# A change to a kernel

A Trainium2 kernel in raw Bass. Each change is traced through the code before it is run; then its result is given, and at the end why.

## The inputs

From the reference program:

~~~python
kernel_name = 'mk_conv_seq_d2_conv_nchw512_r2_3fd8e4'
~~~

The reference program's inputs, by name, type and shape:

~~~text
x: float32 [2, 256, 48, 48]
L0_conv_Wq: float32 [256, 256]
L0_conv_bq: float32 [256]
L0_conv_Wk: float32 [256, 256]
L0_conv_bk: float32 [256]
L0_conv_Wv: float32 [256, 256]
L0_conv_bv: float32 [256]
L0_conv_Wo: float32 [256, 256]
L0_conv_bo: float32 [256]
L0_conv_W1: float32 [1024, 256]
L0_conv_b1: float32 [1024]
L0_conv_g1: float32 [1024]
L0_conv_be1: float32 [1024]
L0_conv_W2: float32 [256, 1024]
L0_conv_b2: float32 [256]
L0_conv_g2: float32 [256]
L0_conv_be2: float32 [256]
L1_conv_g: float32 [1, 256, 1, 1]
L1_conv_w_qkv: float32 [768, 256]
L1_conv_w_out: float32 [256, 256]
L1_conv_b_out: float32 [256]
~~~

## The kernel

This version passes the check below. Parts that the changes do not touch are left out, as marked.

~~~python
from contextlib import ExitStack
import numpy as np
import concourse.bass as bass
from concourse import mybir
F32 = mybir.dt.float32
F32R = mybir.dt.float32r
I32 = mybir.dt.int32
ALU = mybir.AluOpType
ACT = mybir.ActivationFunctionType
AX = mybir.AxisListType
P = 128
B, C, N = 2, 256, 48 * 48
KC = C // P
HEADS, D = 8, 32
# ... lines 15 to 19 left out
BANK = 512
PAIR = 2 * P
PAIRS = N // PAIR
MCH = N // P
PRE = 6
PCOLS = N // PRE
PM = PCOLS // P
# ... lines 27 to 37 left out
NTG = len(TGROUPS)
def cols(start, n):
    return slice(start, start + n) if isinstance(start, int) else bass.ds(start, n)
class Tally:
    semaphore = None
def wait_alone(engine, semaphore, value):
    engine.wait_ge(semaphore, value)
    engine.sem_inc(Tally.semaphore, 1)
def constants(nc, ctx):
    sb = lambda name, shape, dt=F32: ctx.enter_context(nc.sbuf_tensor(name, shape, dt))
    k = {
        "ident": sb("ident", [P, P]),
        "ones": sb("ones", [P, P]),
        "ones_r": sb("ones_r", [P, P], F32R),
        "add_up": sb("add_up", [P, D]),
# ... lines 53 to 56 left out
    Tally.semaphore = ctx.enter_context(nc.semaphore("waits_alone"))
    with nc.Block() as block:
# ... lines 59 to 66 left out
        def _(dve):
            dve.memset(k["ones"][:, :], 1.0)
            dve.memset(k["ones_r"][:, :].bitcast(F32), 1.0)
            for quadrant in range(4):
                rows = slice(D * quadrant, D * quadrant + D)
# ... lines 72 to 74 left out
            for quadrant in range(4):
                rows = slice(D * quadrant, D * quadrant + D)
                dve.tensor_copy(k["add_up"][rows, :], k["ident"][rows, rows])
    return k
def over_steps(engine, step):
    with engine.Fori(0, HEADS) as h:
        for b in range(B):
            head = h * B + b
            with engine.Fori(0, PRE // 2) as half:
                for r in range(2):
                    step(head * PAIRS + half * 2 + r, half * 2 + r, (b + r) % 2, h, b, head)
            for i in range(PRE, PAIRS):
                step(head * PAIRS + i, i, (b + i) % 2, h, b, head)
class BankUses:
    def __init__(self, plain, preparing, before):
        self.plain, self.preparing, self.before = plain, preparing, before
        self.head = PRE * preparing + (PAIRS - PRE) * plain
    def __call__(self, head, i):
        if isinstance(i, int) and i >= PRE:
            return head * self.head + self.before + PRE * self.preparing + (i - PRE) * self.plain
        return head * self.head + self.before + i * self.preparing
def load_projections(sync, w_s, drams, h, loaded):
    for t, w in zip(w_s, drams):
# ... lines 98 to 107 stand in the diff
        self.k_raw, self.k_part = sb("k_raw", [P, PCOLS]), sb("k_part", [P, PCOLS], F32R)
        self.q_raw, self.q_part = sb("q_raw", [P, PAIR]), sb("q_part", [P, PAIR], F32R)
        self.k_stack = [sb(f"k_stack{n}", [P, N], F32R) for n in range(2)]
        self.q_stack = [sb(f"q_stack{n}", [P, PAIR], F32R) for n in range(2)]
        self.v_cols = sb("v_cols", [D, PCOLS])
        self.o_head = [sb(f"o_head{n}", [D, N]) for n in range(2)]
        self.bank = ctx.enter_context(nc.psum_tensor(name + "bank", [P, BANK], F32))
        self.x_loaded, self.bias_loaded = sem("x_loaded"), sem("bias_loaded")
        self.wq_loaded, self.wkv_loaded = sem("wq_loaded"), sem("wkv_loaded")
        self.buffers_set = sem("buffers_set")
        self.bank_filled, self.bank_kept = sem("bank_filled"), sem("bank_kept")
        self.k_stack_ready, self.q_stack_ready = sem("k_stack_ready"), sem("q_stack_ready")
        self.o_ready, self.o_stored = sem("o_ready"), sem("o_stored")
        self.pool_order = sem("pool_order")
# ... lines 122 to 124 left out
        if biases:
            sync.wait_ge(self.buffers_set, 1)
            for t, src in zip((self.bq_s, self.bk_s, self.bv_s), biases):
                for r in range(t.shape[0] // D):
                    sync.dma_start(t[D * r:D * r + D, 0:HEADS],
                                   src).then_inc(self.bias_loaded, 16)
    def load_and_store(self, sync, w_q, w_k, w_v, ao, wait_written):
# ... lines 132 to 144 stand in the diff
            per_head(h, h + 1)
        per_head(HEADS - 1, HEADS - 1)
        sync.wait_ge(self.o_stored, 32 + 16 * HEAD_STEPS)
    def bank_free(self, pe, use):
        if not (isinstance(use, int) and use == 0):
            wait_alone(pe, self.bank_kept, use)
    def project(self, pe, use, out, weights, b, col, n):
        self.bank_free(pe, use)
        for kc in range(KC):
            last = pe.matmul(out, weights[:, kc, :], self.xs[:, kc, b, cols(col, n)],
                             start=kc == 0, stop=kc == KC - 1)
        last.then_inc(self.bank_filled, 1)
    def project_q(self, pe, use, b, i):
        self.project(pe, use, self.bank[:, 0:PAIR], self.wq_s, b, i * PAIR, PAIR)
    def project_k(self, pe, use, b, c):
        self.project(pe, use, self.bank[:, 0:PCOLS], self.wk_s, b, c * PCOLS, PCOLS)
    def project_v(self, pe, use, b, c):
        self.project(pe, use, self.bank[0:D, 0:PCOLS], self.wv_s, b, c * PCOLS, PCOLS)
    def turn_v(self, pe, use):
        self.bank_free(pe, use)
        for m in range(PM):
            last = pe.transpose(self.bank[:, D * m:D * m + D], self.v_cols[:, P * m:P * m + P],
                                self.cst["ident"][0:D, 0:D])
        last.then_inc(self.bank_filled, 1)
    def keep(self, act, use, out, rows, n, bias):
        wait_alone(act, self.bank_filled, use + 1)
        act.activation(out, self.bank[0:rows, 0:n], ACT.Identity, bias=bias).then_inc(self.bank_kept, 1)
    def keep_q(self, act, use, h, pairs_before):
        if not (isinstance(pairs_before, int) and pairs_before == 0):
            act.wait_ge(self.q_stack_ready, pairs_before)
        self.keep(act, use, self.q_raw[:, :], P, PAIR, self.bq_s[:, cols(h, 1)])
    def keep_k(self, act, use, h, chunks_before):
        if not (isinstance(chunks_before, int) and chunks_before == 0):
            act.wait_ge(self.k_stack_ready, chunks_before)
        self.keep(act, use, self.k_raw[:, :], P, PCOLS, self.bk_s[:, cols(h, 1)])
    def keep_v(self, act, use, h):
        self.keep(act, use, self.v_cols[:, :], D, PCOLS, self.bv_s[:, cols(h, 1)])
    def split(self, pool, raw, low, part, out, order, done):
        pool.tensor_scalar(part, raw, 0.0, low[:, 0:1], ALU.add, ALU.mult).then_inc(self.pool_order, 1)
        pool.wait_ge(self.pool_order, order)
        pool.tensor_tensor(out, raw, part.bitcast(F32), ALU.subtract).then_inc(done, 1)
    def split_k(self, pool, use, b, c, order):
        wait_alone(pool, self.bank_kept, use + 1)
        self.split(pool, self.k_raw[:, :], self.cst["k_low"], self.k_part[:, :],
                   self.k_stack[b][:, cols(c * PCOLS, PCOLS)], order, self.k_stack_ready)
    def split_q(self, pool, use, parity, order):
        wait_alone(pool, self.bank_kept, use + 1)
        self.split(pool, self.q_raw[:, :], self.cst["q_low"], self.q_part[:, :],
                   self.q_stack[parity][:, :], order, self.q_stack_ready)
def attention_top(nc, cst, xs, x, w_q, w_k, w_v, b_q, b_k, b_v, ao):
    ctx = ExitStack()
    with ctx:
# ... lines 197 to 203 stand in the diff
        probs_t = [sb(f"probs_t{n}", [P, MCH, P]) for n in range(2)]
        scratch = sb("scratch", [P, N])
        top8 = sb("top8", [P, 2, CHUNKS + 1, 8])
        cand = sb("cand", [P, 2, CAND])
        best = sb("best", [P, 2, TOPK])
        missed = sb("missed", [P, 2])
        flag, flag_t, flags = sb("flag", [P, D]), sb("flag_t", [P, D]), sb("flags", [1, P])
# ... lines 211 to 214 left out
        sums, one_by_sum = sb("sums", [P, 2]), sb("one_by_sum", [P, 2])
        diagonal = [sb(f"diagonal{n}", [P, P]) for n in range(2)]
        parts = sb("parts", [P, PAIR])
        ps_s = ctx.enter_context(nc.psum_tensor("a_ps_s", [P, 5 * BANK], F32))
        ps_t = [ctx.enter_context(nc.psum_tensor(f"a_ps_t{n}", [P, BANK], F32)) for n in range(2)]
        scores_done, scores_kept = sem("scores_done"), sem("scores_kept")
        kth_ready = sem("kth_ready")
        penalty_ready, masked_ready, probs_ready = sem("penalty_ready"), sem("masked_ready"), sem("probs_ready")
        turned, turned_kept = sem("turned"), sem("turned_kept")
        diagonal_ready = sem("diagonal_ready")
        v_projected, v_cols_kept, v_turned, v_kept = (sem("v_projected"), sem("v_cols_kept"), sem("v_turned"),
                                                      sem("v_kept"))
        tops_taken, dve_order = sem("tops_taken"), sem("dve_order")
        block = ctx.enter_context(nc.Block())
        @block.sync
        def _(sync):
            for b in range(B):
                for kc in range(KC):
                    sync.dma_start(xs[:, kc, b, :], x[b, kc * P:kc * P + P, :]).then_inc(sh.x_loaded, 16)
            sh.load_first(sync, w_q, w_k, w_v, (b_q, b_k, b_v))
            sh.load_and_store(sync, w_q, w_k, w_v, ao,
                              lambda head: sync.wait_ge(sh.bank_kept, uses(head, PAIRS)))
        @block.tensor
        def _(pe):
            def score(tile, u, parity, b, first=False):
                if not first:
                    pe.wait_ge(scores_kept, tile)
                for c, n in SCOLS:
                    last = pe.matmul(ps_s[:, c:c + n], sh.q_stack[parity][:, P * u:P * u + P],
                                     sh.k_stack[b][:, c:c + n], start=True, stop=True)
                last.then_inc(scores_done, 1)
            def turn(u, g):
                m0, n = TGROUPS[g]
                bank = ps_t[(NTG * u + g) % 2]
# ... lines 249 to 251 left out
                last.then_inc(turned, 1)
            def weigh(tile, u, g, b):
                pe.wait_ge(turned_kept, tile * NTG + g + 1)
                m0, n = TGROUPS[g]
                for m in range(m0, m0 + n):
                    rows = slice(D * (m % 4), D * (m % 4) + D)
                    last = pe.matmul(sh.bank[rows, P * u:P * u + P], v_s[b][:, m, :], probs_t[u][:, m, :],
                                     start=m < 4, stop=m + 4 >= MCH)
                return last
            pe.wait_ge(sh.x_loaded, 16 * B * KC)
            def project_v(b, c):
                for kc in range(KC):
                    last = pe.matmul(ps_t[0][0:D, 0:PCOLS], sh.wv_s[:, kc, :], xs[:, kc, b, cols(c * PCOLS, PCOLS)],
                                     start=kc == 0, stop=kc == KC - 1)
                last.then_inc(v_projected, 1)
            def turn_v(n):
                wait_alone(pe, v_cols_kept, n + 1)
                for m in range(PM):
                    last = pe.transpose(ps_t[1][:, D * m:D * m + D], sh.v_cols[:, P * m:P * m + P],
                                        cst["ident"][0:D, 0:D])
                last.then_inc(v_turned, 1)
# ... lines 273 to 281 left out
            pe.wait_ge(sh.k_stack_ready, PRE)
            for n in range(2):
                pe.wait_ge(sh.q_stack_ready, n + 1)
                for u in range(2):
                    score(2 * n + u, u, n, 0, first=n + u == 0)
            pe.wait_ge(sh.q_stack_ready, 3)
            score(4, 0, 0, 0)
            def step(pair, i, parity, h, b, head):
                use = uses(head, i)
                tail = isinstance(i, int)
# ... lines 292 to 311 left out
                for g in range(NTG):
# ... lines 313 to 315 left out
                    if g == 3:
                        if tail and i + 3 == PAIRS:
                            pe.wait_ge(sh.k_stack_ready, (head + 2) * PRE)
                        pe.wait_ge(sh.q_stack_ready, pair + 4)
# ... lines 320 to 327 left out
                last.then_inc(sh.bank_filled, 1)
                sh.bank_free(pe, use + 1)
                pe.matmul(sh.bank[0:D, 0:PAIR], cst["add_up"][:, :], parts[:, :], start=True,
                          stop=True).then_inc(sh.bank_filled, 1)
            over_steps(pe, step)
        @block.scalar
        def _(act):
            def keep_v_cols(h, n):
                wait_alone(act, v_projected, n + 1)
                act.activation(sh.v_cols[:, :], ps_t[0][0:D, 0:PCOLS], ACT.Identity,
                               bias=sh.bv_s[:, cols(h, 1)]).then_inc(v_cols_kept, 1)
            def keep_v(b, c, n):
                wait_alone(act, v_turned, n + 1)
                act.activation(v_s[b][:, cols(c * PM, PM), :],
                               ps_t[1][:, 0:PM * D].rearrange("p (m d) -> p m d", d=D),
                               ACT.Copy).then_inc(v_kept, 1)
            def keep_scores(tile, n):
                act.wait_ge(scores_done, tile + 1)
                act.activation(scores[n][:, :], ps_s[:, 0:N], ACT.Copy).then_inc(scores_kept, 1)
# ... lines 347 to 355 left out
            def exponentials(tile, u, parity):
                act.wait_ge(masked_ready, tile + 1)
                act.activation(probs[u][:, :], probs[u][:, :], ACT.Exp, scale=SCALE,
                               bias=minus_max[parity][:, u:u + 1], accum_out=sums[:, u:u + 1]
                               ).then_inc(probs_ready, 1)
            def keep_turned(tile, u, g):
                m0, n = TGROUPS[g]
                act.wait_ge(turned, tile * NTG + g + 1)
                act.activation(probs_t[u][:, m0:m0 + n, :],
                               ps_t[(NTG * u + g) % 2][:, 0:n * P].rearrange("p (m q) -> p m q", q=P),
                               ACT.Copy).then_inc(turned_kept, 1)
# ... lines 367 to 372 left out
            def step(pair, i, parity, h, b, head):
                use = uses(head, i)
                tail = isinstance(i, int)
# ... lines 376 to 397 left out
                act.wait_ge(sh.bank_filled, use + 1)
                act.activation(parts[:, :], sh.bank[:, 0:PAIR], ACT.Copy).then_inc(sh.bank_kept, 1)
                penalty(1, 1 - parity)
                wait_alone(act, sh.o_stored, 16 * (head + 1))
                wait_alone(act, sh.bank_filled, use + 2)
                act.activation(sh.o_head[b][:, cols(i * PAIR, PAIR)], sh.bank[0:D, 0:PAIR],
                               ACT.Copy).then_inc(sh.bank_kept, 1)
            over_steps(act, step)
        @block.gpsimd
        def _(pool):
# ... lines 408 to 413 left out
            def step(pair, i, parity, h, b, head):
                use = uses(head, i)
                tail = isinstance(i, int)
                splits = PRE + 3 + head * (PAIRS + PRE) + (PRE + i if tail else i * 2)
# ... lines 418 to 427 left out
        def _(dve):
# ... lines 429 to 443 left out
            def diagonals(u):
                dve.tensor_scalar(diagonal[u][:, :], cst["ident"][:, :], one_by_sum[:, u:u + 1], None,
                                  ALU.mult).then_inc(diagonal_ready, 1)
# ... lines 447 to 549 left out
def mlp(nc, cst, xs, ao, x1, w_o, b_o, w_1, b_1, g_1, be_1, w_2, b_2, g_2, be_2, g_rms):
    CW = BANK
    NCH = B * N // CW
    ctx = ExitStack()
    with ctx:
        sb = lambda name, shape, dt=F32: ctx.enter_context(nc.sbuf_tensor("m_" + name, shape, dt))
        sem = lambda name: ctx.enter_context(nc.semaphore("m_" + name))
# ... lines 557 to 570 left out
        first_ao_loaded, ao_loaded = sem("first_ao_loaded"), sem("ao_loaded")
        w1_loaded, w2_loaded, vec_loaded = sem("w1_loaded"), sem("w2_loaded"), sem("vec_loaded")
        proj_done, o_ready = sem("proj_done"), sem("o_ready")
        hid_done, hid_kept = sem("hid_done"), sem("hid_kept")
        var1_ready, dev1_ready, bn1_ready, bn_order = (sem("var1_ready"), sem("dev1_ready"), sem("bn1_ready"),
                                                       sem("bn_order"))
        relu_done, y_done, y_kept = sem("relu_done"), sem("y_done"), sem("y_kept")
        var2_ready, dev2_ready, bn2_ready = sem("var2_ready"), sem("dev2_ready"), sem("bn2_ready")
        y_scaled, x1_ready, x1_stored = sem("y_scaled"), sem("x1_ready"), sem("x1_stored")
        squares_ready, sums_done, norm_ready = sem("squares_ready"), sem("sums_done"), sem("norm_ready")
        xn_order, xn_ready = sem("xn_order"), sem("xn_ready")
# ... lines 582 to 605 left out
        def _(pe):
            def project(c):
                pe.wait_ge(o_ready, c)
# ... lines 609 to 613 left out
            def hidden(c):
                pe.wait_ge(o_ready, c + 1)
# ... lines 616 to 651 left out
        def _(act):
            act.sem_inc(hid_kept, 4)
            act.sem_inc(y_kept, KC)
            act.sem_inc(norm_ready, 1)
            act.wait_ge(vec_loaded, 16 * 8)
            with act.Fori(0, NCH) as c:
                for mt in range(MT):
                    act.wait_ge(hid_done, c * MT + mt + 1)
                    act.activation(hid[:, c, mt, :], ps_h[mt % 4][:, :], ACT.Identity,
                                   bias=vec["b_1"][:, mt:mt + 1]).then_inc(hid_kept, 1)
# ... lines 662 to 668 left out
            def keep_y(c):
                for oc in range(KC):
                    act.wait_ge(y_done, c * KC + KC)
                    act.activation(hid[:, c, oc, :], ps_o[:, oc, :], ACT.Identity,
                                   bias=vec["b_2"][:, oc:oc + 1]).then_inc(y_kept, 1)
# ... lines 674 to 693 left out
        def _(dve):
            def residual(c):
# ... lines 696 to 700 left out
                last.then_inc(o_ready, 1)
# ... lines 702 to 706 left out
            def batchnorm(blocks, stats, mean, gamma, beta, scale, shift, var_ready, dev_ready, ready, order):
# ... lines 708 to 710 left out
                dve.wait_ge(bn_order, order + 1)
                dve.tensor_scalar(mean[:, :, 1], mean[:, :, 1], BN_EPS, None, ALU.add).then_inc(var_ready, 1)
                dve.wait_ge(dev_ready, 1)
                dve.reciprocal(scale[:, :], mean[:, :, 1]).then_inc(bn_order, 1)
                dve.wait_ge(bn_order, order + 2)
                dve.tensor_tensor(scale[:, :], scale[:, :], gamma[:, :], ALU.mult).then_inc(bn_order, 1)
                dve.wait_ge(bn_order, order + 3)
                dve.tensor_tensor(shift[:, :], mean[:, :, 0], scale[:, :], ALU.mult).then_inc(bn_order, 1)
                dve.wait_ge(bn_order, order + 4)
                dve.tensor_tensor(shift[:, :], beta[:, :], shift[:, :], ALU.subtract).then_inc(ready, 1)
# ... lines 721 to 729 left out
            with dve.Fori(0, NCH) as c:
                for oc in range(KC):
                    dve.wait_ge(y_kept, c * KC + oc + 1 + KC)
                    dve.bn_stats(stats2[:, oc, cols(c * 6, 6)], hid[:, c, oc, :]).then_inc(xn_order, 1)
# ... lines 734 to 736 left out
            with dve.Fori(0, NCH) as c:
                dve.wait_ge(y_scaled, c + 1)
                dve.tensor_tensor(hid[:, c, 0:KC, :], hid[:, c, 0:KC, :], xf[:, :, cols(c * CW, CW)],
                                  ALU.add).then_inc(x1_ready, 1)
            base = NCH * KC
            with dve.Fori(0, NCH) as c:
# ... lines 743 to 746 left out
                dve.reciprocal(norm, norm).then_inc(xn_order, 1)
                dve.wait_ge(xn_order, base + c * 2 + 2)
                for kc in range(KC):
                    dve.scalar_tensor_tensor(xf[:, kc, cols(c * CW, CW)], hid[:, c, kc, :],
                                             vec["g_rms"][:, kc:kc + 1], norm, ALU.mult, ALU.mult)
            xn = xf[:, :, :]
            dve.drain()
            dve.tensor_scalar(xn, xn, float(C) ** 0.5, None, ALU.mult).then_inc(xn_ready, 1)
            dve.wait_ge(xn_ready, 1)
def attention_full(nc, cst, xs, w_q, w_k, w_v, ao):
    ctx = ExitStack()
    with ctx:
# ... lines 759 to 787 stand in the diff
                if not first:
                    pe.wait_ge(max_ready, tile)
                for c, n in SCOLS:
                    last = pe.matmul(ps_s[:, c:c + n], sh.q_stack[parity][:, P * u:P * u + P],
                                     sh.k_stack[b][:, c:c + n], start=True, stop=True)
                last.then_inc(scores_done, 1)
            def shifted(pair, g, parity, b):
                bank = ps_t[(parity + g) % 2]
                if g == 0:
                    pe.wait_ge(diagonal_ready, pair + 1)
                pe.wait_ge(expo_ready, pair * GROUPS + g + 1)
                for m in range(PER):
                    block_of_k = sh.k_stack[b][:, P * (PER * g + m):P * (PER * g + m) + P]
# ... lines 801 to 813 stand in the diff
                sh.project_v(pe, 3 * c + 1, 0, c)
                sh.turn_v(pe, 3 * c + 2)
            pe.wait_ge(sh.wq_loaded, 64)
            for n in range(2):
                sh.project_q(pe, 3 * PRE + n, 0, n)
            pe.wait_ge(sh.k_stack_ready, PRE)
# ... lines 820 to 874 stand in the diff
                               ACT.Exp, scale=SCALE).then_inc(expo_ready, 1)
            act.wait_ge(sh.buffers_set, 1)
# ... lines 877 to 961 stand in the diff
            def diagonals(pair, parity):
                dve.wait_ge(max_ready, 2 * pair + 2)
                for u in range(2):
                    last = dve.tensor_scalar(minus_max[parity][:, P * u:P * u + P], cst["ident"][:, :],
# ... lines 966 to 993 stand in the diff
    CHB = N // CW
    ctx = ExitStack()
    with ctx:
        sb = lambda name, shape, dt=F32: ctx.enter_context(nc.sbuf_tensor("o_" + name, shape, dt))
        sem = lambda name: ctx.enter_context(nc.semaphore("o_" + name))
        w, bias = sb("w", [P, KC, C]), sb("bias", [P, KC])
        a, y = sb("a", [P, KC, B * N]), sb("y", [P, KC, B * N])
        ps = ctx.enter_context(nc.psum_tensor("o_ps", [P, KC, BANK], F32))
        w_loaded, a_loaded = sem("w_loaded"), [sem(f"a_loaded{b}") for b in range(B)]
        proj_done, added, stored = sem("proj_done"), sem("added"), sem("stored")
        block = ctx.enter_context(nc.Block())
        @block.sync
        def _(sync):
            sync.dma_start(w[:, :, :], w_out.rearrange("(k p) o -> p k o", p=P)).then_inc(w_loaded, 16)
            sync.dma_start(bias[:, :], b_out).then_inc(w_loaded, 16)
            for b in range(B):
                for kc in range(KC):
                    for t, src in ((a, ao), (y, x1)):
                        sync.dma_start(t[:, kc, b * N:b * N + N],
# ... lines 1013 to 1029 stand in the diff
                                             a[:, kc, cols(c * CW + b * N, CW)], start=kc == 0, stop=kc == KC - 1)
                    last.then_inc(proj_done, 1)
        @block.vector
        def _(dve):
            dve.wait_ge(w_loaded, 32)
            for b in range(B):
                dve.wait_ge(a_loaded[b], 64)
                with dve.Fori(0, CHB) as c:
                    dve.wait_ge(proj_done, c + b * CHB + 1)
                    for oc in range(KC):
                        y_c = y[:, oc, cols(c * CW + b * N, CW)]
                        last = dve.scalar_tensor_tensor(y_c, ps[:, oc, 0:CW], bias[:, oc:oc + 1], y_c,
                                                        ALU.add, ALU.add)
                    last.then_inc(added, 1)
def build(nc, t, out, stop=None):
    ao0 = nc.dram_tensor("ao0", [C, B * N], F32).ap()
    x1 = nc.dram_tensor("x1", [C, B * N], F32).ap()
    ao1 = nc.dram_tensor("ao1", [C, B * N], F32).ap()
    ctx = ExitStack()
    with ctx:
        xs = ctx.enter_context(nc.sbuf_tensor("xs", [P, KC, B, N], F32))
        cst = constants(nc, ctx)
# ... lines 1052 to 1058 left out
def per_partition(v, rows=P):
# ... lines 1060 to 1087 left out
~~~

## The check

Each version is built for the chip and then run in the instruction-level simulator with its race detector on. The run must end, and the outputs must be finite and agree with the reference within bounds. A version can fail by a data race, a semaphore race, a deadlock, NaN or inf, wrong values, a read of memory that it has not written, or a refusal by the build. The simulator fills memory that was never written with NaN and refuses most reads of bytes that still belong to an earlier tile. The race detector takes semaphore waits and drains, with what follows from them, as order. Queue order serves between TensorE's matmuls and transposes, except in the row-tile case below; on another engine it does not order a compute instruction's write after an earlier compute instruction's read, whatever the distance. It also counts as data races, when nothing orders them, two engines on one PSUM bank and 32-partition quadrant, reads included; two matmuls from different row tiles of one tiling mode into one bank and quadrant; and two Pool instructions in which different Q7 cores both read or both write the same 16 partitions, the cores being counted from each operand's start partition. A wait on an engine's compute instruction covers its earlier compute instructions. Most reads of SBUF or PSUM bytes last written under another tensor's name are refused, padding included.

## Change 1, to the kernel above

~~~diff
--- before.py
+++ after.py
@@ -98,10 +98,10 @@
         for r in range(t.shape[2] // D):
             sync.dma_start(t[:, :, D * r:D * r + D], w[h]).then_inc(loaded, 16)
 class Shared:
-    def __init__(self, nc, ctx, cst, xs, name, ahead, uses):
+    def __init__(self, nc, ctx, cst, xs, name, ahead, uses, q_use):
         sb = lambda n, shape, dt=F32: ctx.enter_context(nc.sbuf_tensor(name + n, shape, dt))
         sem = lambda n: ctx.enter_context(nc.semaphore(name + n))
-        self.cst, self.xs, self.uses = cst, xs, uses
+        self.cst, self.xs, self.uses, self.q_use = cst, xs, uses, q_use
         self.ahead = ahead
         self.wq_s, self.wk_s, self.wv_s = sb("wq", [P, KC, 4 * D]), sb("wk", [P, KC, 4 * D]), sb("wv", [P, KC, D])
         self.bq_s, self.bk_s, self.bv_s = sb("bq", [P, HEADS + 1]), sb("bk", [P, HEADS + 1]), sb("bv", [D, HEADS + 1])
@@ -132,13 +132,14 @@
         sync.sem_inc(self.o_stored, 32)
         def store(h, b):
             wait_written(h * B + b)
+            wait_alone(sync, self.o_stored, 32 + (h * B + b) * 16)
             sync.dma_start(ao.rearrange("(h d) n -> h d n", d=D)[h, :, b * N:b * N + N],
                            self.o_head[b][:, :]).then_inc(self.o_stored, 16)
         def per_head(h, h_next):
             sync.wait_ge(self.bank_filled, self.uses(h * B, PRE))
             load_projections(sync, (self.wk_s, self.wv_s), (w_k, w_v), h_next, self.wkv_loaded)
             store(h, 0)
-            sync.wait_ge(self.bank_filled, self.uses(h * B + 1, PAIRS - self.ahead - 1) + 1)
+            sync.wait_ge(self.bank_filled, self.uses(h * B + 1, PAIRS - self.ahead - 1) + self.q_use + 1)
             load_projections(sync, (self.wq_s,), (w_q,), h_next, self.wq_loaded)
             store(h, 1)
         with sync.Fori(0, HEADS - 1) as h:
@@ -197,7 +198,7 @@
         sb = lambda name, shape, dt=F32: ctx.enter_context(nc.sbuf_tensor("a_" + name, shape, dt))
         sem = lambda name: ctx.enter_context(nc.semaphore("a_" + name))
         uses = BankUses(plain=3, preparing=4, before=PRE + 3)
-        sh = Shared(nc, ctx, cst, xs, "a_", 3, uses)
+        sh = Shared(nc, ctx, cst, xs, "a_", 3, uses, 0)
         v_s = [sb(f"v{n}", [P, MCH, D]) for n in range(2)]
         scores = [sb(f"scores{n}", [P, N]) for n in range(4)]
         probs = [sb(f"probs{n}", [P, N]) for n in range(2)]
@@ -759,29 +760,30 @@
         sb = lambda name, shape, dt=F32: ctx.enter_context(nc.sbuf_tensor("b_" + name, shape, dt))
         sem = lambda name: ctx.enter_context(nc.semaphore("b_" + name))
         GROUPS, PER = MCH // 2, 2
-        uses = BankUses(plain=2, preparing=5, before=3 * PRE + 2)
-        sh = Shared(nc, ctx, cst, xs, "b_", 2, uses)
-        v_raw = sb("v_raw", [P, PM, D])
-        v_stack = [sb(f"v_stack{n}", [P, MCH, 3 * D], F32R) for n in range(2)]
+        ADDED_BY_POOL = 5
+        uses = BankUses(plain=3, preparing=6, before=3 * PRE + 3)
+        sh = Shared(nc, ctx, cst, xs, "b_", 3, uses, 2)
+        v_s = [sb(f"v{n}", [P, MCH, D]) for n in range(2)]
         expo = [sb(f"expo{n}", [P, MCH, PAIR]) for n in range(2)]
-        high, low = sb("high", [P, MCH, PAIR], F32R), sb("low", [P, MCH, PAIR], F32R)
+        pool_sum = [sb(f"pool_sum{n}", [P, PER, PAIR]) for n in range(2)]
+        dve_sum = [sb(f"dve_sum{n}", [P, PER, PAIR]) for n in range(2)]
         row_max = sb("row_max", [P, 2])
         minus_max = [sb(f"minus_max{n}", [P, PAIR], F32R) for n in range(2)]
-        av_high, av_low, av_sum = sb("av_high", [D, PAIR]), sb("av_low", [D, PAIR]), sb("av_sum", [D, PAIR])
-        rden = sb("rden", [D, PAIR])
+        parts = sb("parts", [P, 2, PAIR])
+        whole = sb("whole", [D, 2, PAIR])
+        one_by_sum = sb("one_by_sum", [D, PAIR])
         ps_s = ctx.enter_context(nc.psum_tensor("b_ps_s", [P, 5 * BANK], F32))
         ps_t = [ctx.enter_context(nc.psum_tensor(f"b_ps_t{n}", [P, PER, PAIR], F32)) for n in range(2)]
         scores_done, max_ready, diagonal_ready = sem("scores_done"), sem("max_ready"), sem("diagonal_ready")
         shifted_done, expo_ready = sem("shifted_done"), sem("expo_ready")
-        high_ready, low_ready = sem("high_ready"), sem("low_ready")
-        v_split = sem("v_split")
-        rden_ready = sem("rden_ready")
+        pool_added, dve_added = sem("pool_added"), sem("dve_added")
+        one_by_sum_ready = sem("one_by_sum_ready")
         block = ctx.enter_context(nc.Block())
         @block.sync
         def _(sync):
             sh.load_first(sync, w_q, w_k, w_v, None)
             sh.load_and_store(sync, w_q, w_k, w_v, ao,
-                              lambda head: sync.wait_ge(sh.o_ready, (head + 1) * PAIRS))
+                              lambda head: sync.wait_ge(sh.o_ready, (head + 1) * PAIRS + 1))
         @block.tensor
         def _(pe):
             def score(tile, u, parity, b, first=False):
@@ -801,13 +803,22 @@
                     pe.matmul(bank[:, m, :], cst["ones_r"][:, :], minus_max[parity][:, :], start=True, stop=False)
                     last = pe.matmul(bank[:, m, :], block_of_k, sh.q_stack[parity][:, :], start=False, stop=True)
                 last.then_inc(shifted_done, 1)
-            def weigh(pair, g, b):
-                pe.wait_ge(low_ready, pair * GROUPS + g + 1)
-                for m in range(PER * g, PER * g + PER):
-                    for part in (high, low):
-                        last = pe.matmul(sh.bank[0:3 * D, 0:PAIR], v_stack[b][:, m, :], part[:, m, :],
-                                         start=m == 0 and part is high, stop=m == MCH - 1 and part is low)
-                return last
+            def weigh(pair, groups, parity, b):
+                for g in groups:
+                    pe.wait_ge(expo_ready, pair * GROUPS + g + 3)
+                    for m in range(PER * g, PER * g + PER):
+                        rows = slice(D * (m % 4), D * (m % 4) + D)
+                        pe.matmul(sh.bank[rows, 0:PAIR], v_s[b][:, m, :], expo[parity][:, m, :],
+                                  start=m < 4, stop=m + 4 >= MCH)
+            def add_up_keys(pair, parity):
+                pe.wait_ge(pool_added, (pair + 1) * (ADDED_BY_POOL - 1))
+                pe.wait_ge(dve_added, (pair + 1) * (GROUPS - ADDED_BY_POOL - 1))
+                for n, t in enumerate((pool_sum[parity], dve_sum[parity])):
+                    for m in range(PER):
+                        quadrant = PER * n + m
+                        last = pe.matmul(sh.bank[D * quadrant:D * quadrant + D, PAIR:2 * PAIR],
+                                         cst["ones"][:, 0:D], t[:, m, :], start=True, stop=True)
+                last.then_inc(sh.bank_filled, 1)
             pe.wait_ge(sh.wkv_loaded, 80)
             for c in range(PRE):
                 sh.project_k(pe, 3 * c, 0, c)
@@ -820,55 +831,63 @@
             pe.wait_ge(sh.q_stack_ready, 1)
             for u in range(2):
                 score(u, u, 0, 0, first=u == 0)
-            for g in range(2):
+            sh.project_q(pe, 3 * PRE + 2, 0, 2)
+            pe.wait_ge(sh.q_stack_ready, 2)
+            for g in range(GROUPS):
                 shifted(0, g, 0, 0)
+                if g in (1, 5):
+                    score(2 + g // 5, g // 5, 1, 0)
             def step(pair, i, parity, h, b, head):
                 use = uses(head, i)
                 tail = isinstance(i, int)
-                last_step = tail and i == PAIRS - 1
-                next_b = 1 - b if last_step else b
+                b_1 = 1 - b if tail and i + 1 >= PAIRS else b
+                b_2 = 1 - b if tail and i + 2 >= PAIRS else b
+                next_shifted = lambda g: shifted(pair + 1, g, 1 - parity, b_1)
+                sh.bank_free(pe, use)
+                weigh(pair, range(0, 3), parity, b)
+                next_shifted(0)
+                weigh(pair, range(3, 6), parity, b)
+                next_shifted(1)
+                weigh(pair, range(6, 9), parity, b)
+                add_up_keys(pair, parity)
                 if tail and i + 2 == PAIRS:
+                    pe.wait_ge(sh.k_stack_ready, (head + 2) * PRE)
+                pe.wait_ge(sh.q_stack_ready, pair + 3)
+                score(2 * pair + 4, 0, parity, b_2)
+                next_shifted(2)
+                sh.bank_free(pe, use + 1)
+                pe.matmul(sh.bank[0:D, :], cst["add_up"][:, :], parts[:, :, :], start=True,
+                          stop=True).then_inc(sh.bank_filled, 1)
+                next_shifted(3)
+                if tail and i + 3 == PAIRS:
                     pe.wait_ge(sh.wq_loaded, 64 * (h + b + 1))
-                if tail and i + 2 >= PAIRS:
-                    sh.project_q(pe, use, 1 - b, i + 2 - PAIRS)
+                if tail and i + 3 >= PAIRS:
+                    sh.project_q(pe, use + 2, 1 - b, i + 3 - PAIRS)
                 else:
-                    sh.project_q(pe, use, b, i + 2)
-                shifted(pair, 2, parity, b)
-                if last_step:
-                    pe.wait_ge(sh.k_stack_ready, (head + 2) * PRE)
-                pe.wait_ge(sh.q_stack_ready, pair + 2)
-                score(2 * pair + 2, 0, 1 - parity, next_b)
-                shifted(pair, 3, parity, b)
+                    sh.project_q(pe, use + 2, b, i + 3)
+                next_shifted(4)
+                score(2 * pair + 5, 1, parity, b_2)
                 if not tail:
                     pe.wait_ge(sh.wkv_loaded, 80 * (h + b + 1))
-                    sh.project_k(pe, use + 1, 1 - b, i)
-                shifted(pair, 4, parity, b)
-                if not tail:
-                    sh.project_v(pe, use + 2, 1 - b, i)
-                shifted(pair, 5, parity, b)
-                if not tail:
-                    sh.turn_v(pe, use + 3)
-                score(2 * pair + 3, 1, 1 - parity, next_b)
-                sh.bank_free(pe, use + 1 if tail else use + 4)
-                pe.wait_ge(v_split, (head + 1) * PRE)
-                weigh(pair, 0, b)
-                for g in range(6, GROUPS):
-                    shifted(pair, g, parity, b)
-                    weigh(pair, 2 * g - 11, b)
-                    weigh(pair, 2 * g - 10, b)
-                for g in range(2):
-                    shifted(pair + 1, g, 1 - parity, next_b)
-                weigh(pair, 7, b)
-                weigh(pair, 8, b).then_inc(sh.bank_filled, 1)
+                    sh.project_k(pe, use + 3, 1 - b, i)
+                next_shifted(5)
+                if not tail:
+                    sh.project_v(pe, use + 4, 1 - b, i)
+                next_shifted(6)
+                if not tail:
+                    sh.turn_v(pe, use + 5)
+                next_shifted(7)
+                next_shifted(8)
             over_steps(pe, step)
         @block.scalar
         def _(act):
             act.sem_inc(expo_ready, 2)
+            act.sem_inc(sh.o_ready, 1)
             def keep_turned_v(use, b, c):
                 wait_alone(act, sh.bank_filled, use + 1)
-                turned = sh.bank[:, 0:PM * D].rearrange("p (m d) -> p m d", d=D)
-                act.activation(v_stack[b][:, cols(c * PM, PM), 0:D], turned, ACT.Copy)
-                act.activation(v_raw[:, :, :], turned, ACT.Copy).then_inc(sh.bank_kept, 1)
+                act.activation(v_s[b][:, cols(c * PM, PM), :],
+                               sh.bank[:, 0:PM * D].rearrange("p (m d) -> p m d", d=D),
+                               ACT.Copy).then_inc(sh.bank_kept, 1)
             def exponentials(pair, g, parity):
                 act.wait_ge(shifted_done, pair * GROUPS + g + 1)
                 act.activation(expo[parity][:, PER * g:PER * g + PER, :], ps_t[(parity + g) % 2][:, :, :],
@@ -877,85 +896,74 @@
             for c in range(PRE):
                 sh.keep_k(act, 3 * c, 0, c)
                 sh.keep_v(act, 3 * c + 1, 0)
-                if c:
-                    act.wait_ge(v_split, c)
                 keep_turned_v(3 * c + 2, 0, c)
-            for n in range(2):
+            for n in range(3):
                 sh.keep_q(act, 3 * PRE + n, 0, n)
-            for g in range(2):
+            for g in range(GROUPS):
                 exponentials(0, g, 0)
             def step(pair, i, parity, h, b, head):
                 use = uses(head, i)
                 tail = isinstance(i, int)
-                sh.keep_q(act, use, h + b if tail and i + 2 >= PAIRS else h, pair + 2)
-                exponentials(pair, 2, parity)
-                exponentials(pair, 3, parity)
-                if not tail:
-                    sh.keep_k(act, use + 1, h + b, (head + 1) * PRE + i)
-                exponentials(pair, 4, parity)
-                if not tail:
-                    sh.keep_v(act, use + 2, h + b)
-                exponentials(pair, 5, parity)
-                if not tail:
-                    act.wait_ge(v_split, (head + 1) * PRE + i)
-                    keep_turned_v(use + 3, 1 - b, i)
-                for g in range(6, GROUPS):
-                    exponentials(pair, g, parity)
-                for g in range(2):
-                    exponentials(pair + 1, g, 1 - parity)
-                act.wait_ge(sh.o_ready, pair)
-                act.wait_ge(sh.bank_filled, (use + 1 if tail else use + 4) + 1)
-                for n, t in enumerate((av_high, av_low, av_sum)):
-                    last = act.activation(t[:, :], sh.bank[D * n:D * n + D, 0:PAIR], ACT.Copy)
-                last.then_inc(sh.bank_kept, 1)
+                next_exponentials = lambda g: exponentials(pair + 1, g, 1 - parity)
+                next_exponentials(0)
+                next_exponentials(1)
+                act.wait_ge(sh.bank_filled, use + 1)
+                act.activation(parts[:, :, :], sh.bank[:, :], ACT.Copy).then_inc(sh.bank_kept, 1)
+                next_exponentials(2)
+                act.wait_ge(sh.o_ready, pair + 1)
+                act.wait_ge(sh.bank_filled, use + 2)
+                act.activation(whole[:, :, :], sh.bank[0:D, :], ACT.Copy).then_inc(sh.bank_kept, 1)
+                next_exponentials(3)
+                sh.keep_q(act, use + 2, h + b if tail and i + 3 >= PAIRS else h, pair + 3)
+                next_exponentials(4)
+                if not tail:
+                    sh.keep_k(act, use + 3, h + b, (head + 1) * PRE + i)
+                next_exponentials(5)
+                if not tail:
+                    sh.keep_v(act, use + 4, h + b)
+                next_exponentials(6)
+                if not tail:
+                    keep_turned_v(use + 5, 1 - b, i)
+                next_exponentials(7)
+                next_exponentials(8)
             over_steps(act, step)
+        def add_groups(engine, added, total, pair, groups, parity):
+            block_of = lambda g: expo[parity][:, PER * g:PER * g + PER, :]
+            for n, g in enumerate(groups[1:]):
+                engine.wait_ge(expo_ready, pair * GROUPS + g + 3)
+                if n:
+                    engine.wait_ge(added, pair * (len(groups) - 1) + n)
+                engine.tensor_tensor(total[parity][:, :, :], total[parity][:, :, :] if n else block_of(groups[0]),
+                                     block_of(g), ALU.add).then_inc(added, 1)
         @block.gpsimd
         def _(pool):
-            def split_v(use, b, c):
-                wait_alone(pool, sh.bank_kept, use + 1)
-                v_high = v_stack[b][:, cols(c * PM, PM), 0:D]
-                pool.tensor_tensor(v_stack[b][:, cols(c * PM, PM), D:2 * D], v_raw[:, :, :],
-                                   v_high.bitcast(F32), ALU.subtract).then_inc(v_split, 1)
-            def low_part(pair, g, parity):
-                pool.wait_ge(high_ready, pair * GROUPS + g + 1)
-                blocks = slice(PER * g, PER * g + PER)
-                pool.tensor_tensor(low[:, blocks, :], expo[parity][:, blocks, :], high[:, blocks, :].bitcast(F32),
-                                   ALU.subtract).then_inc(low_ready, 1)
+            def add_up(pair, parity):
+                add_groups(pool, pool_added, pool_sum, pair, range(ADDED_BY_POOL), parity)
             for c in range(PRE):
                 sh.split_k(pool, 3 * c, 0, c, c + 1)
-                split_v(3 * c + 2, 0, c)
             for n in range(2):
                 sh.split_q(pool, 3 * PRE + n, n, PRE + n + 1)
+            add_up(0, 0)
+            pool.wait_ge(shifted_done, GROUPS)
+            sh.split_q(pool, 3 * PRE + 2, 0, PRE + 3)
             def step(pair, i, parity, h, b, head):
                 use = uses(head, i)
                 tail = isinstance(i, int)
-                order = PRE + 2 + head * (2 * PAIRS + PRE) + (PRE + i * 2 if tail else i * 3)
-                for g in range(4):
-                    low_part(pair, g, parity)
-                if not tail:
-                    sh.split_k(pool, use + 1, 1 - b, i, order + 1)
-                for g in range(4, 6):
-                    low_part(pair, g, parity)
-                if not tail:
-                    split_v(use + 3, 1 - b, i)
-                    order = order + 1
-                for g in range(6, GROUPS):
-                    low_part(pair, g, parity)
-                pool.wait_ge(shifted_done, pair * GROUPS + GROUPS)
-                sh.split_q(pool, use, parity, order + 1)
-                pool.wait_ge(rden_ready, pair + 1)
-                pool.tensor_tensor(av_high[:, :], av_high[:, :], av_low[:, :], ALU.add).then_inc(sh.pool_order, 1)
-                pool.wait_ge(sh.pool_order, order + 2)
+                splits = PRE + 3 + head * (PAIRS + PRE) + (PRE + i if tail else i * 2)
+                add_up(pair + 1, 1 - parity)
+                pool.wait_ge(one_by_sum_ready, pair + 1)
                 pool.wait_ge(sh.o_stored, 16 * (head + 1))
-                pool.tensor_tensor(sh.o_head[b][:, cols(i * PAIR, PAIR)], av_high[:, :], rden[:, :],
+                pool.tensor_tensor(sh.o_head[b][:, cols(i * PAIR, PAIR)], whole[:, 0, :], one_by_sum[:, :],
                                    ALU.mult).then_inc(sh.o_ready, 1)
+                if not tail:
+                    sh.split_k(pool, use + 3, 1 - b, i, splits + 1)
+                pool.wait_ge(shifted_done, (pair + 2) * GROUPS)
+                sh.split_q(pool, use + 2, 1 - parity, splits + (1 if tail else 2))
             over_steps(pool, step)
         @block.vector
         def _(dve):
-            def high_part(pair, g, parity):
-                dve.wait_ge(expo_ready, pair * GROUPS + g + 3)
-                blocks = slice(PER * g, PER * g + PER)
-                dve.tensor_copy(high[:, blocks, :], expo[parity][:, blocks, :]).then_inc(high_ready, 1)
+            def add_up(pair, parity):
+                add_groups(dve, dve_added, dve_sum, pair, range(ADDED_BY_POOL, GROUPS), parity)
             def maximum(tile, u):
                 dve.wait_ge(scores_done, tile + 1)
                 dve.tensor_reduce(row_max[:, u:u + 1], ps_s[:, 0:N], AX.X, ALU.max).then_inc(max_ready, 1)
@@ -966,28 +974,21 @@
                                              row_max[:, u:u + 1], -1.0, ALU.mult, ALU.mult)
                 last.then_inc(diagonal_ready, 1)
             for t in (sh.bq_s, sh.bk_s, sh.bv_s):
-                dve.memset(t[:, :], 0.0)
-            for t in v_stack:
-                last = dve.memset(t[:, :, 2 * D:3 * D].bitcast(F32), 1.0)
+                last = dve.memset(t[:, :], 0.0)
             last.then_inc(sh.buffers_set, 1)
-            for u in range(2):
-                maximum(u, u)
-            diagonals(0, 0)
+            for pair in range(2):
+                for u in range(2):
+                    maximum(2 * pair + u, u)
+                diagonals(pair, pair)
+            add_up(0, 0)
             def step(pair, i, parity, h, b, head):
                 use = uses(head, i)
-                tail = isinstance(i, int)
-                dve.wait_ge(sh.bank_filled, use)
-                for g in range(3):
-                    high_part(pair, g, parity)
-                maximum(2 * pair + 2, 0)
-                for g in range(3, 6):
-                    high_part(pair, g, parity)
-                maximum(2 * pair + 3, 1)
-                diagonals(pair + 1, 1 - parity)
-                for g in range(6, GROUPS):
-                    high_part(pair, g, parity)
-                dve.wait_ge(sh.bank_kept, (use + 1 if tail else use + 4) + 1)
-                dve.reciprocal(rden[:, :], av_sum[:, :]).then_inc(rden_ready, 1)
+                maximum(2 * pair + 4, 0)
+                wait_alone(dve, sh.bank_kept, use + 2)
+                dve.reciprocal(one_by_sum[:, :], whole[:, 1, :]).then_inc(one_by_sum_ready, 1)
+                maximum(2 * pair + 5, 1)
+                diagonals(pair + 2, parity)
+                add_up(pair + 1, 1 - parity)
             over_steps(dve, step)
 def output(nc, xs, ao, x1, w_out, b_out, out):
     CW = N // PRE
@@ -1013,17 +1014,18 @@
                                        src[kc * P:kc * P + P, b * N:b * N + N]).then_inc(a_loaded[b], 16)
             for b in range(B):
                 with sync.Fori(0, CHB) as c:
-                    sync.wait_ge(added, c + b * CHB + 1)
+                    sync.wait_ge(added, c + b * CHB + 2)
                     sync.dma_start(out[b].rearrange("(k p) n -> p k n", p=P)[:, :, cols(c * CW, CW)],
                                    y[:, :, cols(c * CW + b * N, CW)]).then_inc(stored, 16)
             sync.wait_ge(stored, 16 * B * CHB)
         @block.tensor
         def _(pe):
+            pe.sem_inc(added, 1)
             pe.wait_ge(w_loaded, 32)
             for b in range(B):
                 pe.wait_ge(a_loaded[b], 64)
                 with pe.Fori(0, CHB) as c:
-                    pe.wait_ge(added, c + b * CHB)
+                    pe.wait_ge(added, c + b * CHB + 1)
                     for oc in range(KC):
                         for kc in range(KC):
                             last = pe.matmul(ps[:, oc, 0:CW], w[:, kc, P * oc:P * oc + P],
~~~

### Trace

1. Hunks in order.
- `Shared.__init__` gains `q_use`.
- `store` gains `wait_alone(sync, self.o_stored, ...)`; the wait before the `wq_s` reload adds `q_use`.
- `attention_top` passes `q_use` 0.
- `attention_full`: `uses` becomes 3/6/21, `ahead` 3, `q_use` 2; new `v_s`, `pool_sum`, `dve_sum`, `parts`, `whole`, `one_by_sum`, semaphores `pool_added`, `dve_added`, `one_by_sum_ready`; the store wait on `o_ready` gains 1.
- PE: new `weigh`, `add_up_keys` into `sh.bank`; new prologue and step order.
- ACT: `o_ready` preset to 1; `keep_turned_v` writes `v_s`; step copies `parts`, `whole`.
- Pool, DVE: `add_groups` reads `expo`; `split_v`, `low_part`, `high_part` and `dve.wait_ge(sh.bank_filled, use)` go.
- `output`: `added` preset to 1, waits shifted.

2. Numbers. PAIRS = 9, MCH = 18, GROUPS = 9, 144 steps. A step with i < 6 fills the bank six times (use: weighted values and key sums; use+1: `add_up`; +2 q; +3 k; +4 v; +5 turn), a tail step three. The prologue fills 18 + 3 = 21, matching `before`. ACT keeps in the same order. One head is 36 + 9 = 45 uses.

3. Sync. `o_stored` starts at 32, so the new wait for head n is 32 + 16n, all earlier stores; head 0 passes at once. Does the `wq_s` reload overtake the last projection of head h? Step i = 5 of b = 1 projects pair 8 as use+2; `uses(h*B+1, 5) + 2 + 1` is its completion. Step i = 6 then waits `wq_loaded` ≥ 64(h+2). With `ahead` 3 and `q_use` 0, `attention_top` keeps its old count. `uses(h*B, PRE)` covers the last k and v projection of b = 0. The store wait `(head+1)*PAIRS + 1` matches the preset 1.

4. Counters against deadlock. `expo_ready` is 2 plus the exponentials done, so `pair*GROUPS + g + 3` is exponential (pair, g) and `+ g + 1` is the one two earlier. That one last read the same `ps_t`, since the bank index runs (n + g) mod 2 continuously with nine groups a pair. `parity` is (b + i) mod 2, which equals pair mod 2 (pair 9: b = 1, i = 0, parity 1). Pool adds four times a pair and DVE three, matching `(pair+1)*4` and `(pair+1)*3`. `pool_order`: prologue splits 1 to 9; pair 0 uses 10 and 11; i = 6 has `splits` = 21 and uses 22. In step 0, PE `project_q` needs `whole` kept, and ACT `keep_q` needs `q_stack_ready` 3 from the prologue. Pool `add_up(1)` needs exponentials (1, 0..4), which ACT issues after `keep_q` and before `keep_k`. Pool `split_k` precedes its wait on `shifted_done` 18. `score(5)` needs `max_ready` 5, from DVE's first step instruction. No cycle forms.

5. PSUM flags. In `weigh`, m = 0..3 start quadrants 0..3, columns 0:256, and later m accumulate. `add_up_keys` uses `start=True` in columns 256:512 of the same quadrants; the Trainium skill, "PSUM — Partial Sum Buffer", states that this clears the bits of the whole bank and quadrant but not the data. It comes after `weigh(pair, range(6, 9))`, so no accumulation follows and the sums survive. All these matmuls have K = 128, one row tile. The `add_up` matmul writes 512 fp32 columns, one bank, after `bank_free(use + 1)`. Its moving operand is the contiguous [128, 2, 256] `parts`; the ACT copies pair [P, 2, 256] with [P, 512], equal in element count.

6. Is `expo[1-parity]` overwritten while pair−1 is still read? In step `pair`, ACT starts with `next_exponentials(0)`, writing blocks 0:2 of `expo[1-parity]`, after `shifted_done` for (pair+1, 0). The readers of pair−1 were PE `weigh` in step pair−1, and Pool and DVE `add_up(pair-1)`. PE waited `pool_added` and `dve_added` for pair−1 in `add_up_keys` of step pair−1, earlier in its queue than `shifted(pair+1, 0)`, so the wait on `shifted_done` covers all three. For pair 0, `expo[1]` is fresh.

7. `pool_sum[1-parity]`, `dve_sum[1-parity]`. The first write of `add_up(pair+1)` waits for exponential (pair+1, 1), or (pair+1, 6) on DVE, which follows a PE `shifted` issued after `add_up_keys(pair-1)`, the last reader. The in-place adds wait on `added` for n ≥ 1. Pool operands all start at partition 0.

8. `parts`, `whole`, `one_by_sum`. ACT rewrites `parts` after `bank_filled` ≥ use+1, a PE instruction later than the previous `add_up` matmul. `whole` is rewritten after `o_ready` ≥ pair+1, the Pool product of pair−1, which had waited for the reciprocal of pair−1. DVE writes `one_by_sum` after `bank_kept` ≥ use+2, the copy that followed that `o_ready` wait, so Pool's earlier read is over. Pool reads `whole[:, 0, :]` after `one_by_sum_ready`, which carries the copy. Each is written under its own name before its first read.

9. `minus_max`, `row_max`, `ps_s`. `diagonals(pair+2, parity)` overwrites `minus_max[parity]`, read by `shifted(pair, ·)` in step pair−1; it waits `max_ready` 2·pair+6, which follows `score(2*pair+5)`, later on PE. In the prologue `diagonals(1, 1)` writes a fresh buffer. Can `maximum(2*pair+4, 0)` overwrite `row_max[:, 0]` while `diagonals(pair+1)` reads it, with the old `bank_filled` wait gone? Its score is issued after `next_shifted(0)`, which waited `diagonal_ready` ≥ pair+2. In the prologue, `score(2)` follows `shifted(0, 0)`, which waited `diagonal_ready` 1. `score` waits `max_ready` ≥ tile before rewriting `ps_s`.

10. `q_stack`, `k_stack`, `v_s`. `split_q` writes `q_stack[1-parity]` after `shifted_done` ≥ (pair+2)·9, the last `shifted` of pair+1; the scores of pair+1 came earlier on PE. The prologue split of pair 2 waits for 9. `k_stack[1-b]` is rewritten from step 0 of a head; its last readers were `shifted` in step i = 7 and `score` in step i = 6 of the previous head, ahead of `project_k`, which `bank_kept` carries. At i = 7 the wait `(head+2)*PRE` precedes `score` on `b_2`, and `shifted` on `b_1` at i = 8 follows it. `v_s[1-b]` is written after `turn_v`, later than the previous head's `weigh`; `bank_free(pe, use)` orders its reads after `keep_turned_v`. `q_part` is rewritten after `keep_q`, which waits `q_stack_ready` ≥ pair+3.

11. Last trip, pair 143: h + b = 8, bias column 8 exists; `wq_loaded` needs 64·9, and eight reloads plus the first give it. The look-ahead for pairs 144 to 146 is issued on every engine, so all waits are met.

12. Space. `high` and `low` (36 KiB) go; the additions are about 13 KiB beside a smaller v, so use falls. PSUM stays 5 + 2 + 1 banks.

13. `output`. With `added` preset on PE, chunk n is done at n + 2, the sync wait; PE waits n + 1, chunk n−1. Is the preset ordered before DVE's first increment? It is a sequencer instruction issued before the matmuls whose `proj_done` DVE awaits. Likewise the `o_ready` preset precedes ACT's copies that Pool's first increment depends on.

14. Weighing. No step reached a fault; counts, flags and values agree. The riskiest new access is the early write of `expo[1-parity]`, closed by `act.wait_ge(shifted_done, ...)` through the waits in `add_up_keys`. A semaphore race on the presets or a build refusal of the reshaped copies remains the residual risk. The version should pass.

Verdict before the run: it passes the check (chance of passing: 77 in 100).

### Result

The version passed the check.

## Why change 1 passed

A near version failed with a semaphore race:

~~~text
SemaphoreRace: Pool (I-10830) waits for semaphore $166 b_o_stored >= 64, which can be met by SP (I-6145) (incremented it to 64) and also by SP (I-6124) (incremented it to 80): on hardware the wait may pass after either.
~~~

From that version to this one:

~~~diff
--- before.py
+++ after.py
@@ -133,4 +133,5 @@
         def store(h, b):
             wait_written(h * B + b)
+            wait_alone(sync, self.o_stored, 32 + (h * B + b) * 16)
             sync.dma_start(ao.rearrange("(h d) n -> h d n", d=D)[h, :, b * N:b * N + N],
                            self.o_head[b][:, :]).then_inc(self.o_stored, 16)
~~~

The weak place is `o_stored`, on which Pool waits before it writes `o_head[b]`: `pool.wait_ge(sh.o_stored, 16 * (head + 1))`. With the preset of 32, the value 64 is the wait of head 3 and must mean that stores 0 and 1 have landed, since store 1 reads `o_head[1]`.

The message gives the fault: two SP instructions, likely the stores of heads 1 and 2, can each meet that wait. The Trainium skill, "DMA: Bandwidth & Descriptors", agrees: completion is not FIFO per issuing engine, and with two DMAs in flight on one semaphore the later one can fill the count. `wait_alone(sync, self.o_stored, 32 + (h * B + b) * 16)` holds store n until all earlier stores have landed. For n = 2 it waits for 64, so store 2 cannot contribute to 64.

The earlier kernel passed without the line. By the code, its last Pool write of head n+1 waited for 16·(n+2), meant to order store n−1 before store n+1, but nothing printed ordered store n+1 after the wait for 16·(n+3), which counts store n. Why the check accepted it there is not shown. The pass does not show behaviour on the chip.

The trace in hindsight. Step 4 is false in one detail: of exponentials (1, 0..4), ACT issues 0 to 3 before `keep_q` and only 4 between `keep_q` and `keep_k`; its conclusion that no cycle forms stands. Step 3 counted the added wait correctly as 32 + 16n, but tested it only for passing. It never paired it with Pool's `16 * (head + 1)` wait, so the write of `o_head[b]` against the earlier store was not traced. Step 14 named `expo[1-parity]` as the riskiest access and left out `o_stored`.

Steps 4 and 6 to 10 closed the other counts and orders. Steps 3 and 11 rested on left-out lines: the `load_first` counts. Step 13 leaned on issue order for the presets. The result settles both residual doubts for the check: the presets raised no race, and the build took the [P, 512] to [P, 2, 256] copies.

To carry over. Where several DMAs increment one semaphore and another engine waits for an intermediate count, check whether each DMA which that count leaves out is issued only after a wait for the full count of the earlier ones, or is ordered after the other engine's wait; either is enough. Redo this check when a change reschedules the waiter.
